# A change to a kernel

A Trainium2 kernel in raw Bass. Each change is traced through the code before it is run; then its result is given, and at the end why.

## The inputs

The reference program's inputs, by name, type and shape:

~~~text
x: float32 [32, 56, 128]
ctx_1024: float32 [32, 1500, 128]
L0_attn_w_qkv: float32 [384, 128]
L0_attn_w_proj: float32 [128, 128]
L0_attn_b_proj: float32 [128]
L0_xattn_wq: float32 [128, 128]
L0_xattn_wk: float32 [128, 128]
L0_xattn_wv: float32 [128, 128]
L0_xattn_w_proj: float32 [128, 128]
L0_xattn_b_proj: float32 [128]
L0_ffn_bn_gamma: float32 [128]
L0_ffn_bn_beta: float32 [128]
L0_ffn_w_q: float32 [2048, 128]
L0_ffn_keys_p: float32 [8, 32, 2, 128]
L0_ffn_down: float32 [8192, 128]
L0_ffn_up: float32 [8192, 128]
~~~

## The kernel

This version passes the check below. Parts that the changes do not touch are left out, as marked.

~~~python
import concourse.bass as bass
from concourse import mybir
from contextlib import ExitStack
F32 = mybir.dt.float32
F16 = mybir.dt.float16
U16 = mybir.dt.uint16
ALU = mybir.AluOpType
ACT = mybir.ActivationFunctionType
AX = mybir.AxisListType
B, T, C = 32, 56, 128
CTX = 1500
HEADS, HD = 16, 8
NH, NK, TOPK = 8, 32, 8
TP = 64
PAIRS = B // 2
AHEAD = 3
LOOPED = PAIRS - 2 * AHEAD
TOK = B * T
VW = 2 * HD + 2
ROWS = 125
NT = CTX // ROWS
BANK = 512
TG = 4
NG = NT // TG
SPREAD = 112
RING = 4
TILE = 128
DUOS = TOK // (2 * TILE)
EXPERTS = NK * NK
U, V = 128, 8
HK = NH * TOPK
NCAND = 20
SPANS = ((0, 1, 8, 0), (1, 1, 4, 8), (2, 2, 2, 12), (4, 4, 1, 16))
LN_EPS = 1e-5
BN_EPS = 1e-5
W_UP = 16384.0
PACK_A = [("wq", C), ("wqs", C), ("wk", C), ("wks", C), ("wv", C), ("wproj", C),
          ("xwq", C), ("xwk", C), ("xwv", C), ("xproj", C), ("ident", C), ("cos", 2 * TP), ("sin", 2 * TP),
          ("slot", 4), ("group", 4), ("bias1", C), ("bias2", C), ("gamma", 1), ("beta", 1)]
PACK_B = [("keys", 2 * NH * NK), ("down", EXPERTS), ("up", EXPERTS)]
def columns(pack):
    at, out = 0, {}
    for name, n in pack:
        out[name] = (at, at + n)
        at += n
    return out, at
class Chain:
    def __init__(self, eng, sem):
        self.eng, self.sem, self.base, self.n = eng, sem, 0, 0
    def did(self, ins):
        ins.then_inc(self.sem, 1)
        self.n += 1
        return ins
    def wait(self, but=0):
        self.eng.wait_ge(self.sem, self.base + self.n - but)
    def wait_apart(self, stand, but=0):
        self.wait(but)
        self.eng.sem_inc(stand, 1)
    def enter(self, i, per_pass):
        self.start, self.per_pass = self.n, per_pass
        self.base = i * per_pass
    def leave(self, passes):
        assert self.n - self.start == self.per_pass, (self.n - self.start, self.per_pass)
        self.n, self.base = self.start + self.per_pass * passes, 0
def decoder_block(nc, x, zeros, ctx, pack_a, pack_b, pack_q, out):
    ca, na = columns(PACK_A)
    cb, nb = columns(PACK_B)
    with ExitStack() as stack:
        def sb(name, shape, dt=F32):
            return stack.enter_context(nc.sbuf_tensor(name, shape, dt))
        def sem(name):
            return stack.enter_context(nc.semaphore(name))
        KA = sb("KA", [128, na])
        KB = sb("KB", [128, nb])
        def wa(name):
            return KA[:, ca[name][0]:ca[name][1]]
        def wb(name):
            return KB[:, cb[name][0]:cb[name][1]]
        ident = wa("ident")
        XA = sb("XA", [128, 4 * PAIRS * C])
        def xpart(n):
            return XA[:, n * PAIRS * C:(n + 1) * PAIRS * C].rearrange("p (a c) -> p a c", c=C)
# ... lines 83 to 98 left out
        CTXF = 2 * NT * C
        ARENA = RING * CTXF + 2 * CTXF + 2 * CTX + NT * 128 + 1536
        AR = sb("AR", [128, ARENA])
        used = [0]
        def take(n):
            at = used[0]
            used[0] += n
            assert used[0] <= ARENA, (used[0], ARENA)
            return AR[:, at:at + n]
        ring = [take(CTXF).rearrange("p (b t c) -> p b t c", b=2, t=NT) for _ in range(RING)]
        after_ring = used[0]
        ctxT = [take(2 * CTX).rearrange("p (b g m) -> p b g m", b=2, g=NG) for _ in range(2)]
        prob2 = [take(CTX) for _ in range(2)]
        prob2T = take(NT * 128).rearrange("p (t n) -> p t n", t=NT)
        q2 = [take(128) for _ in range(2)]
        o2 = take(128)
        oT = take(128)
        used[0] = after_ring
        xc = [take(C) for _ in range(2)]
        xcT = [take(128) for _ in range(2)]
        rope = take(4 * 128)
        rot_q = take(128)
        rot_k = take(128)
        qx = [take(4 * 128).rearrange("p (g n) -> p g n", g=4) for _ in range(2)]
        kx = [take(4 * 128).rearrange("p (g n) -> p g n", g=4) for _ in range(2)]
        prob1 = [take(HEADS * TP).rearrange("p (h k) -> p h k", h=HEADS) for _ in range(2)]
        prob1T = take(HEADS // 2 * 128).rearrange("p (h n) -> p h n", n=128)
        vx = [take(2 * HEADS // 2 * VW).rearrange("p (b h d) -> p b h d", b=2, d=VW) for _ in range(2)]
        att = take(C)
        attT = take(C)
        used[0] = 0
        gelu = take(V * TOK).rearrange("p (v n) -> p v n", v=V)
        pick_u = take(U * TILE // 2).bitcast(F16).rearrange("p (u n) -> p u n", u=U)
        neg1 = sb("neg1", [128, HEADS])
        inv1 = sb("inv1", [128, HEADS])
        max2 = sb("max2", [128, 1])
        nb2 = sb("nb2", [128, 1])
        sum2 = sb("sum2", [128, 2])
        inv2 = sb("inv2", [128, 2])
        bst = sb("bst", [128, 4, 6])
        bmv = sb("bmv", [128, 2])
        bsc = sb("bsc", [128, 4])
# ... lines 141 to 159 left out
        pick_v = sb("pick_v", [128, V, TILE], F16)
        b_hi = sb("b_hi", [128, 2 * V, TILE], F16)
        b_lo = sb("b_lo", [128, 2 * V, TILE], F16)
        act_w = x2[:, :, :].rearrange("p a c -> p (a c)").rearrange("p (t v n) -> p t v n", t=2, v=V)
        iota_v = sb("iota_v", [128, V, TILE], U16)
        iota_c = sb("iota_c", [128, NCAND, HK], U16)
        res = sb("res", [128, 2, C])
        PS = stack.enter_context(nc.psum_tensor("PS", [128, 8, BANK], F32))
        X_BANKS = (5, 6)
        Q_BANKS = (3, 7)
        T_BANKS_0 = ((1, 2),) * 3
        T_BANKS = ((3, 4), (5, 6), (3, 4))
        P_BANKS = (5, 6, 3)
        def bank(n, a=0, b=BANK):
            return PS[:, n, a:b]
        s = {n: sem(n) for n in (
            "x_in ka_in kb_in out_done ctx0 ctx1 ctx2 ctx3 "
            "dve pool apart apart_pool zeros_done folded fold_copied "
            "ln1_var ln1_std xc_ready xcT_psum xcT_ready qk_psum rope_ready rot_q_ready kx_ready qx_ready bias_added "
            "s1_psum s1_read v_psum vx_ready p1_ready p1T_psum p1T_ready o1_psum att_ready attT_psum attT_ready "
            "y1_psum x1_done "
            "ln_var ln_std ln_done t_psum t_copied q2_psum q2_copied q2_ready "
            "cT_psum0 cT_psum1 cT_a cT_d s2_psum m2_ready p2_ready p2T_psum p2T_a p2T_d o2_psum o2_ready o2T_psum oT_ready y2_psum x2_done "
            "bn_var bn_std bn_ready h_psum h_done iota_done "
            "xbn_ready sim_psum sim_read best_ready weight_ready index_ready hit_ready expert_ready "
            "x2s_ready ew_psum ew_copied ew_read picks mix_psum bank_spread mix_copied mixed out_psum res_ready").split()}
        block = stack.enter_context(nc.Block())
        @block.sync
        def _(sp):
            sp.sem_inc(s["out_done"], 16)
            rows_out = out.rearrange("b t c -> (b t) c")
            for b in range(2):
                sp.dma_start(x0[b * TP:b * TP + T, :, :],
                             x.rearrange("(a b) t c -> b t a c", b=2)[b]).then_inc(s["x_in"], 16)
                sp.dma_start(x0[b * TP + T:(b + 1) * TP, :, :], zeros).then_inc(s["x_in"], 16)
            sp.dma_start(KA[:, :], pack_a).then_inc(s["ka_in"], 16)
            sp.dma_start(KB[:, :], pack_b).then_inc(s["kb_in"], 16)
            def load(p, slot):
                src = ctx[bass.ds(2 * p, 2), :, :].rearrange("b (p t) c -> p b t c", t=NT)
                for a, z in ((0, SPREAD), (SPREAD, ROWS)):
                    sp.dma_start(ring[slot][a:z], src[a:z]).then_inc(s[f"ctx{slot}"], 16)
            for p in range(RING):
                load(p, p)
            sp.wait_ge(s["bias_added"], PAIRS)
            sp.dma_start(fwq, pack_q).then_inc(s["kb_in"], 16)
            with sp.Fori(0, PAIRS // RING - 1) as i:
# ... lines 206 to 214 left out
        def _(pool):
            ch = Chain(pool, s["pool"])
            for n in range(2):
                ch.did(nc.gpsimd.memset(prob1[n][:, :, T:TP], 0.0))
                ch.did(nc.gpsimd.memset(vx[n], 0.0))
            ch.wait()
            for n in range(2):
                ch.did(nc.gpsimd.memset(vx[n][0:TP, :, :, 2 * HD:2 * HD + 1], 1.0))
            ch.wait()
            for n in range(2):
                ch.did(nc.gpsimd.memset(vx[n][TP:128, :, :, 2 * HD + 1:VW], 1.0))
            ch.wait()
            pool.sem_inc(s["zeros_done"], 1)
            pool.wait_ge(s["ka_in"], 16)
            pool.wait_ge(s["x_in"], 64)
            def rotate(p, par):
                pool.wait_ge(s["rope_ready"], p + 1)
                pool.sem_inc(s["apart_pool"], 1)
                nc.gpsimd.tensor_tensor(rot_q, rope[:, 0:128], rope[:, 256:384], ALU.add).then_inc(s["rot_q_ready"], 1)
                pool.wait_ge(s["rot_q_ready"], p + 1)
                pool.sem_inc(s["apart_pool"], 1)
                nc.gpsimd.tensor_tensor(qx[par], rot_q.rearrange("p (o n) -> p o n", o=1).to_broadcast([128, 4, 128]),
                                        wa("group").rearrange("p (g o) -> p g o", o=1).to_broadcast([128, 4, 128]), ALU.mult).then_inc(s["qx_ready"], 1)
                nc.gpsimd.tensor_tensor(x1[:, bass.ds(p, 1), :], x0[:, bass.ds(p, 1), :],
                                        wa("bias1").rearrange("p (o c) -> p o c", o=1), ALU.add).then_inc(s["bias_added"], 1)
                pool.wait_ge(s["qx_ready"], p + 1)
                pool.sem_inc(s["apart_pool"], 1)
            rotate(0, 0)
            rotate(1, 1)
            with pool.Fori(1, PAIRS // 2) as i:
                for j in range(2):
                    rotate(2 * i + j, j)
            ch.did(nc.gpsimd.memset(b_hi[:, :, :], 0.0))
            ch.did(nc.gpsimd.memset(b_lo[:, :, :], 0.0))
            ch.did(nc.gpsimd.iota(iota_v[:, :, :], pattern=[[1, V], [0, TILE]], base=0, channel_multiplier=0))
            ch.did(nc.gpsimd.iota(iota_c[:, :, :], pattern=[[1, NCAND], [0, HK]], base=0, channel_multiplier=0))
            ch.did(nc.gpsimd.tensor_copy(ident16[:, :], ident))
            ch.wait()
            pool.sem_inc(s["iota_done"], 1)
            pool.wait_ge(s["q2_copied"], 1)
            for p in range(2):
                nc.gpsimd.tensor_copy(q2[p], q2T[:, p * 128:(p + 1) * 128]).then_inc(s["q2_ready"], 1)
            pool.wait_ge(s["q2_copied"], 4)
            with pool.Fori(0, PAIRS // 2 - 1) as i:
                for j in range(2):
                    pool.wait_ge(s["s2_psum"], 2 * i + (j + 1))
                    pool.sem_inc(s["apart_pool"], 1)
                    nc.gpsimd.tensor_copy(q2[j], q2T[:, bass.ds((2 * i + 2 + j) * 128, 128)]).then_inc(s["q2_ready"], 1)
            def experts(i, t):
                pool.wait_ge(s["index_ready"], 2 * i + (t + 1))
                pool.sem_inc(s["apart_pool"], 1)
                ch.did(nc.gpsimd.tensor_scalar(idf[:, t, 0], idx[:, t, 0], float(NK), 0.0, ALU.mult, ALU.add))
                ch.did(nc.gpsimd.tensor_copy(idf[:, t, 1], idx[:, t, 1]))
                ch.wait()
                for a0, na_, nb_, at in SPANS:
                    ch.did(nc.gpsimd.tensor_tensor(
                        cexp[:, at:at + na_ * nb_, t, :].rearrange("p (a b) h -> p a b h", b=nb_),
                        idf[:, t, 0, :, a0:a0 + na_].rearrange("p h (a o) -> p a o h", o=1).to_broadcast([128, na_, nb_, NH]),
                        idf[:, t, 1, :, 0:nb_].rearrange("p h (o b) -> p o b h", o=1).to_broadcast([128, na_, nb_, NH]), ALU.add))
                ch.wait()
                pool.wait_ge(s["hit_ready"], 2 * i + (t + 1))
                h4 = hit[:, :, t, :].rearrange("p c (h k) -> p c h k", h=NH)
                nc.gpsimd.tensor_tensor(h4, h4, cexp[:, :, t, :].rearrange("p c (h o) -> p c h o", o=1).to_broadcast([128, NCAND, NH, TOPK]),
                                        ALU.mult).then_inc(s["expert_ready"], 1)
            def residual(i):
                for t in range(2):
                    last = nc.gpsimd.tensor_copy(x2s[:, t, :], x2T[:, bass.ds(i * 2 * TILE + t * TILE, TILE)])
                last.then_inc(s["x2s_ready"], 1)
            def mix(i):
                pool.wait_ge(s["mix_copied"], i + 1)
                pool.wait_ge(s["h_done"], (V // 2) * (i + 1))
                pool.sem_inc(s["apart_pool"], 1)
                for t in range(2):
                    nc.gpsimd.tensor_tensor(act_w[:, t], act_w[:, t], gelu[:, :, bass.ds(i * 2 * TILE + t * TILE, TILE)], ALU.mult).then_inc(s["mixed"], 1)
            pool.wait_ge(s["t_copied"], 8)
            residual(0)
            experts(0, 0)
# ... lines 292 to 294 left out
            def duo(i, ahead=True):
                mix(i - 1)
                if ahead:
                    experts(i + 1, 0)
                pool.wait_ge(s["out_psum"], i)
                pool.sem_inc(s["apart_pool"], 1)
                residual(i)
                if ahead:
                    experts(i + 1, 1)
# ... lines 304 to 310 left out
        def within(p):
            return not isinstance(p, int) or 0 <= p < PAIRS
        def after(p, n):
            return not isinstance(p, int) or p >= n
        def before(i, n):
            return not isinstance(i, int) or i + n < DUOS
        def self_attention(eng, step, chain=None, per_pass=0):
            for p in range(-AHEAD, AHEAD):
                step(p, p % 2)
            with eng.Fori(0, LOOPED // 2) as i:
                if chain:
                    chain.enter(i, per_pass)
                for j in range(2):
                    step(2 * i + (AHEAD + j), (AHEAD + j) % 2)
            if chain:
                chain.leave(LOOPED // 2)
            for p in range(AHEAD + LOOPED, PAIRS + 2):
                step(p, p % 2)
        @block.scalar
        def _(act):
            def ctx_copies(p, par, groups=range(NG), banks=T_BANKS):
                for g in groups:
                    act.wait_ge(s["cT_psum1"], NG * p + (g + 1))
                    nc.scalar.activation(ctxT[par][:, 1, g, :], bank(banks[g][1], 0, TG * ROWS), ACT.Copy).then_inc(s["cT_a"], 1)
            def table_ahead(n):
                nc.scalar.activation(spare[:, n:n + 1], ident[:, 0:1], ACT.Sqrt)
            act.wait_ge(s["ln1_var"], 1)
            nc.scalar.activation(rstd[:, :], veps[:, :], ACT.Sqrt).then_inc(s["ln1_std"], 1)
            act.sem_inc(s["res_ready"], 1)
            act.wait_ge(s["zeros_done"], 1)
            def softmax(p, par):
                act.wait_ge(s["s1_read"], p + 1)
                nc.scalar.activation(prob1[par][:, :, 0:T], prob1[par][:, :, 0:T], ACT.Exp, scale=HD ** -0.5).then_inc(s["p1_ready"], 1)
            def att_copy(p):
                act.wait_ge(s["attT_psum"], p + 1)
                nc.scalar.activation(attT, bank(7, 0, 128), ACT.Copy).then_inc(s["attT_ready"], 1)
            def values(p, par):
                act.wait_ge(s["v_psum"], p + 1)
                if after(p, 2):
                    act.wait_ge(s["o1_psum"], p - 1)
                for a in range(2):
                    r = slice(a * TP, (a + 1) * TP)
                    nc.scalar.activation(vx[par][r, :, :, a * HD:(a + 1) * HD], bank(5, 0, 128)[r].rearrange("p (b h d) -> p b h d", b=2, d=HD),
                                         ACT.Copy).then_inc(s["vx_ready"], 1)
            def row_copy(p, par):
                act.wait_ge(s["xcT_psum"], p + 1)
                nc.scalar.activation(xcT[par], bank(6, 256, 384), ACT.Copy).then_inc(s["xcT_ready"], 1)
            def prob_copy(p):
                for g in range(2):
                    act.wait_ge(s["p1T_psum"], 2 * p + (g + 1))
                    nc.scalar.activation(prob1T[:, 4 * g:4 * g + 4, :], bank(3 + g).rearrange("p (h n) -> p h n", h=4), ACT.Copy).then_inc(s["p1T_ready"], 1)
            def step(p, par):
                if within(p - 1):
                    softmax(p - 1, 1 - par)
# ... lines 365 to 384 left out
            def prob_copies(p):
                for g in (0, 2):
                    act.wait_ge(s["p2T_psum"], NG * p + (g + 1))
                    nc.scalar.activation(prob2T[0:ROWS, g * TG:(g + 1) * TG, :],
                                         bank(P_BANKS[g])[0:ROWS, :].rearrange("p (t n) -> p t n", t=TG),
                                         ACT.Copy).then_inc(s["p2T_a"], 1)
            def exps(p, par):
                act.wait_ge(s["m2_ready"], p + 1)
                nc.scalar.activation(prob2[par].rearrange("p (g m) -> p g m", g=NG), PS[:, 0:NG, 0:TG * ROWS], ACT.Exp,
                                     bias=nb2[:, 0:1], scale=0.25, accum_out=sum2[:, par:par + 1]).then_inc(s["p2_ready"], 1)
            def out_copy(p):
                act.wait_ge(s["o2T_psum"], p + 1)
                nc.scalar.activation(oT, bank(7, 128, 256), ACT.Copy).then_inc(s["oT_ready"], 1)
            def rows_copy(g):
                act.wait_ge(s["t_psum"], g + 1)
                nc.scalar.activation(xl2T[:, g * BANK:(g + 1) * BANK], bank(X_BANKS[g % 2]), ACT.Copy).then_inc(s["t_copied"], 1)
            def queries_copy(g):
                act.wait_ge(s["q2_psum"], g + 1)
                nc.scalar.activation(q2T[:, g * BANK:(g + 1) * BANK], bank(Q_BANKS[g % 2]), ACT.Copy).then_inc(s["q2_copied"], 1)
# ... lines 404 to 414 left out
            exps(1, 1)
            def step(p, par):
                out_copy(p - 1)
                ctx_copies(p + 1, 1 - par)
                prob_copies(p)
                exps(p + 1, 1 - par)
# ... lines 421 to 433 left out
            for n, dst in enumerate((x2T, xlT)):
                for g in range(4):
                    act.wait_ge(s["t_psum"], 4 * n + g + 5)
                    nc.scalar.activation(dst[:, g * 448:(g + 1) * 448].rearrange("p (a t) -> p a t", t=T),
                                         bank(4 * n + g).rearrange("p (a t) -> p a t", t=TP)[:, :, 0:T], ACT.Copy).then_inc(s["t_copied"], 1)
            act.wait_ge(s["bn_var"], 1)
            nc.scalar.activation(bsc[:, 1:2], bsc[:, 0:1], ACT.Sqrt).then_inc(s["bn_std"], 1)
            act.wait_ge(s["bn_ready"], 1)
            def normed(i, t):
                act.wait_ge(s["sim_psum"], 2 * i + (t + 1))
                nc.scalar.activation(xbn[:, t, :], xlT[:, bass.ds(i * 2 * TILE + t * TILE, TILE)], ACT.Identity,
                                     scale=bsc[:, 2:3], bias=bsc[:, 3:4]).then_inc(s["xbn_ready"], 1)
            def weights(i, t):
                act.wait_ge(s["best_ready"], 2 * i + (t + 1))
                if after(i, 1) and t == 0:
                    act.wait_ge(s["ew_psum"], i)
                nc.scalar.activation(weight[:, t, :].rearrange("p (h k) -> p h k", h=NH), best[:, t], ACT.Sigmoid).then_inc(s["weight_ready"], 1)
            def mix_copies(i):
                act.wait_ge(s["mix_psum"], i + 2)
                for b in range(4):
                    last = nc.scalar.activation(act_w[:, :, :, b * 32:(b + 1) * 32].rearrange("p t v n -> p (t v) n"),
                                                bank(b).rearrange("p (n w) -> p w n", w=2 * V), ACT.Copy, scale=1.0 / W_UP)
                last.then_inc(s["mix_copied"], 1)
            def rows(i):
                act.wait_ge(s["out_psum"], i + 1)
                act.wait_ge(s["out_done"], 16 * i + 16)
                nc.scalar.activation(res[:, :, :], bank(7, 0, 256).rearrange("p (t c) -> p t c", t=2), ACT.Copy).then_inc(s["res_ready"], 1)
            def gelus(i):
                for r in range(V // 2):
                    act.wait_ge(s["h_psum"], (V // 2) * i + (r + 1))
                    nc.scalar.activation(gelu[:, 2 * r:2 * r + 2, bass.ds(i * 2 * TILE, 2 * TILE)],
                                         bank(6 + r % 2).rearrange("p (v n) -> p v n", v=2), ACT.Gelu).then_inc(s["h_done"], 1)
            def expert_copies(i):
                act.wait_ge(s["ew_psum"], i + 1)
                nc.scalar.activation(eT[:, :], bank(6, 0, 128), ACT.Copy)
                nc.scalar.activation(w_hi[:, :], bank(6, 128, 256), ACT.Copy, scale=W_UP).then_inc(s["ew_copied"], 1)
# ... lines 470 to 497 left out
        def _(dve):
            ch = Chain(dve, s["dve"])
            def variances(done):
                ch.wait()
                for p in range(PAIRS):
                    ch.did(nc.vector.bn_aggr(mv[:, p, :], stats[:, p, :]))
                ch.wait()
                nc.vector.tensor_scalar_add(veps[:, :], mv[:, :, 1], LN_EPS).then_inc(s[done], 1)
            def pair_stats(src, p):
                ch.did(nc.vector.bn_stats(stats[:, bass.ds(p, 1), :].rearrange("p o c -> p (o c)"), src[:, bass.ds(p, 1), :].rearrange("p o c -> p (o c)")))
            def layer_norm(src):
                ch.did(nc.vector.reciprocal(rstd[:, :], rstd[:, :]))
                ch.wait()
                for p in range(PAIRS):
                    last = nc.vector.tensor_scalar(xn_[:, p, :], src[:, p, :], mv[:, p, 0:1], rstd[:, p:p + 1], ALU.subtract, ALU.mult)
                    if p % 4 == 3:
                        last.then_inc(s["ln_done"], 1)
                    else:
                        last.then_inc(s["dve"], 1)
                        ch.n += 1
            def ctx_copies(p, par, groups=range(NG), banks=T_BANKS):
                for g in groups:
                    dve.wait_ge(s["cT_psum0"], NG * p + (g + 1))
                    nc.vector.tensor_copy(ctxT[par][:, 0, g, :], bank(banks[g][0], 0, TG * ROWS)).then_inc(s["cT_d"], 1)
            dve.wait_ge(s["x_in"], 64)
            for p in range(PAIRS):
                ch.did(nc.vector.bn_stats(stats[:, p, :], x0[:, p, :]))
            variances("ln1_var")
            dve.wait_ge(s["ln1_std"], 1)
            ch.did(nc.vector.reciprocal(rstd[:, :], rstd[:, :]))
            ch.wait()
            dve.wait_ge(s["ka_in"], 16)
            def normed(p, par):
                nc.vector.tensor_scalar(xc[par], x0[:, bass.ds(p, 1), :].rearrange("p o c -> p (o c)"), mv[:, bass.ds(p, 1), 0],
                                        rstd[:, bass.ds(p, 1)], ALU.subtract, ALU.mult).then_inc(s["xc_ready"], 1)
            def rotate(p, par):
                dve.wait_ge(s["qk_psum"], p + 1)
                if after(p, 1):
                    dve.wait_ge(s["rot_q_ready"], p)
                nc.vector.tensor_tensor(rope.rearrange("p (t r n) -> p t r n", t=2, r=2), bank(0).rearrange("p (t r n) -> p t r n", t=2, r=2),
                                        KA[:, ca["cos"][0]:ca["sin"][1]].rearrange("p (t o n) -> p t o n", t=2, o=1).to_broadcast([128, 2, 2, 128]),
                                        ALU.mult).then_inc(s["rope_ready"], 1)
                dve.wait_ge(s["rope_ready"], p + 1)
                if after(p, 1):
                    dve.wait_ge(s["kx_ready"], p)
                ch.did(nc.vector.tensor_tensor(rot_k, rope[:, 128:256], rope[:, 384:512], ALU.add))
                ch.wait()
                nc.vector.tensor_tensor(kx[par], rot_k.rearrange("p (o n) -> p o n", o=1).to_broadcast([128, 4, 128]),
                                        wa("slot").rearrange("p (g o) -> p g o", o=1).to_broadcast([128, 4, 128]), ALU.mult).then_inc(s["kx_ready"], 1)
            def softmax(p, par):
                dve.wait_ge(s["s1_psum"], p + 1)
                S = PS[:, 1:3, :].rearrange("p b (h k) -> p (b h) k", k=TP)[:, :, 0:T]
                ch.did(nc.vector.tensor_reduce(neg1[:, :], S, AX.X, ALU.max, negate=True))
                ch.wait()
                nc.vector.tensor_tensor(prob1[par][:, :, 0:T], S, neg1[:, :].rearrange("p (h o) -> p h o", o=1).to_broadcast([128, HEADS, T]),
                                        ALU.add).then_inc(s["s1_read"], 1)
            def normalise1(p):
                dve.wait_ge(s["o1_psum"], p + 1)
                o = bank(6, 0, HEADS // 2 * VW).rearrange("p (h d) -> p h d", d=VW)
                ch.did(nc.vector.reciprocal(inv1[:, :].rearrange("p (h a) -> p h a", a=2), o[:, :, 2 * HD:VW]))
                ch.wait()
                nc.vector.tensor_tensor(att.rearrange("p (h a d) -> p h a d", a=2, d=HD), o[:, :, 0:2 * HD].rearrange("p h (a d) -> p h a d", a=2),
                                        inv1[:, :].rearrange("p (h a o) -> p h a o", a=2, o=1).to_broadcast([128, HEADS // 2, 2, HD]),
                                        ALU.mult).then_inc(s["att_ready"], 1)
            def residual1(p):
                dve.wait_ge(s["y1_psum"], p + 1)
                dve.wait_ge(s["bias_added"], p + 1)
                nc.vector.tensor_tensor(x1[:, bass.ds(p, 1), :], bank(7, 128, 256).rearrange("p (o n) -> p o n", o=1),
                                        x1[:, bass.ds(p, 1), :], ALU.add).then_inc(s["x1_done"], 1)
                dve.wait_ge(s["x1_done"], p + 1)
                pair_stats(x1, p)
            def step(p, par):
                if within(p - 2):
                    normalise1(p - 2)
                if within(p + 1):
                    rotate(p + 1, 1 - par)
                if within(p + 3):
                    normed(p + 3, 1 - par)
                if within(p):
                    softmax(p, par)
                if isinstance(p, int) and p >= PAIRS:
                    ctx_copies(0, 0, (p - PAIRS,), T_BANKS_0)
                if within(p - 2):
                    residual1(p - 2)
            self_attention(dve, step, ch, 2 * 4)
            variances("ln_var")
            def maximum(p):
                dve.wait_ge(s["s2_psum"], p + 1)
                ch.did(nc.vector.tensor_reduce(max2[:, :], PS[:, 0:NG, 0:TG * ROWS], AX.XY, ALU.max))
                ch.wait()
                nc.vector.tensor_scalar_mul(nb2[:, :], max2[:, :], -0.25).then_inc(s["m2_ready"], 1)
            def prob_copy(p, par):
                dve.wait_ge(s["p2_ready"], p + 1)
                nc.vector.reciprocal(inv2[:, par:par + 1], sum2[:, par:par + 1]).then_inc(s["dve"], 1)
                ch.n += 1
                dve.wait_ge(s["p2T_psum"], NG * p + 2)
                nc.vector.tensor_copy(prob2T[0:ROWS, TG:2 * TG, :],
                                      bank(P_BANKS[1])[0:ROWS, :].rearrange("p (t n) -> p t n", t=TG)).then_inc(s["p2T_d"], 1)
            def residual(p, par):
                dve.wait_ge(s["y2_psum"], p + 1)
                nc.vector.tensor_tensor(x2[:, bass.ds(p, 1), :], bank(7, 256, 384).rearrange("p (o n) -> p o n", o=1),
                                        x1[:, bass.ds(p, 1), :], ALU.add).then_inc(s["x2_done"], 1)
                dve.wait_ge(s["x2_done"], p + 2)
                pair_stats(x2, p)
            def normalise(p, par):
                dve.wait_ge(s["o2_psum"], p + 1)
                nc.vector.tensor_scalar(o2, bank(7, 0, 128), inv2[:, par:par + 1], None, ALU.mult).then_inc(s["o2_ready"], 1)
            ctx_copies(0, 0, (2,), T_BANKS_0)
            dve.wait_ge(s["ln_std"], 1)
            layer_norm(x1)
            dve.wait_ge(s["ln_done"], 4)
            ch.did(nc.vector.tensor_tensor(x1, x1, wa("bias2").rearrange("p (o c) -> p o c", o=1).to_broadcast([128, PAIRS, C]), ALU.add))
            ch.wait()
            dve.sem_inc(s["x2_done"], 1)
            maximum(0)
            ctx_copies(1, 1)
            prob_copy(0, 0)
            maximum(1)
            def step(p, par):
                normalise(p - 1, 1 - par)
                ctx_copies(p + 1, 1 - par)
                residual(p - 1, 1 - par)
                prob_copy(p, par)
                maximum(p + 1)
# ... lines 622 to 637 left out
            for g in range(4):
                dve.wait_ge(s["t_copied"], 8 + g + 1)
                ch.did(nc.vector.bn_stats(bst[:, g, :], xlT[:, g * 448:(g + 1) * 448]))
            ch.wait()
            ch.did(nc.vector.bn_aggr(bmv[:, :], bst[:, :, :].rearrange("p a b -> p (a b)")))
            ch.wait()
            nc.vector.tensor_scalar_add(bsc[:, 0:1], bmv[:, 1:2], BN_EPS).then_inc(s["bn_var"], 1)
            dve.wait_ge(s["bn_std"], 1)
            ch.did(nc.vector.reciprocal(bsc[:, 0:1], bsc[:, 1:2]))
            ch.wait()
            ch.did(nc.vector.tensor_tensor(bsc[:, 2:3], bsc[:, 0:1], wa("gamma"), ALU.mult))
            ch.wait()
            ch.did(nc.vector.tensor_tensor(bsc[:, 0:1], bmv[:, 0:1], bsc[:, 2:3], ALU.mult))
            ch.wait()
            nc.vector.tensor_tensor(bsc[:, 3:4], wa("beta"), bsc[:, 0:1], ALU.subtract).then_inc(s["bn_ready"], 1)
            dve.sem_inc(s["sim_read"], 2)
            def best_keys(i, t):
# ... lines 655 to 661 left out
                def places(a):
                    for h in range(NH):
                        ch.did(nc.vector.max_index(i_t[:, a, h, :], v_t[:, a, h, :], sim[:, a, h, :]))
# ... lines 665 to 668 left out
                places(0)
                ch.wait(but=NH)
                for a0, na_, nb_, at in SPANS:
                    ch.did(nc.vector.tensor_tensor(
# ... lines 673 to 677 left out
                for h in range(NH):
                    ch.did(nc.vector.max(best[:, t, h, :], cand[:, t, h, :]))
                ch.wait(but=NH)
                dve.sem_inc(s["sim_read"], 1)
                dve.sem_inc(s["index_ready"], 1)
                ch.wait_apart(s["apart"])
                dve.sem_inc(s["best_ready"], 1)
                for h in range(NH):
                    ch.did(nc.vector.max_index(pos[:, t, h, :], best[:, t, h, :], cand[:, t, h, :]))
                ch.wait()
                if after(i, 1):
                    dve.wait_ge(s["ew_psum"], i)
# ... lines 690 to 692 left out
            def picks(i):
# ... lines 694 to 697 left out
                dve.wait_ge(s["mix_psum"], i + 1)
                ch.wait()
                dve.sem_inc(s["ew_read"], 1)
                ch.did(nc.vector.tensor_tensor(pick_v[:, :, :], ev[:, :].rearrange("p (o n) -> p o n", o=1).to_broadcast([128, V, TILE]),
                                               iota_v[:, :, :], ALU.is_equal))
                ch.did(nc.vector.tensor_tensor(eu8[:, :, :], eu[:, :].rearrange("p (o n) -> p o n", o=1).to_broadcast([128, V, TILE]),
                                               iota_v[:, :, :], ALU.bitwise_xor))
                ch.wait()
                for t in range(2):
                    for dst, w in ((b_hi, w_hi), (b_lo, w_lo)):
# ... lines 708 to 710 left out
                for a in range(U // V):
                    ch.did(nc.vector.tensor_single_scalar(pick_u[:, a * V:(a + 1) * V, :], eu8[:, :, :], a * V, op=ALU.is_equal))
                ch.wait()
                dve.sem_inc(s["picks"], 1)
            dve.wait_ge(s["iota_done"], 1)
            for t in range(2):
                best_keys(0, t)
            def duo(i):
                best_keys(i + 1, 0)
                picks(i)
                best_keys(i + 1, 1)
# ... lines 722 to 728 left out
            for b in range(4):
                dve.wait_ge(s["bank_spread"], b + 1)
                for t in range(2):
                    n0 = (DUOS - 1) * 2 * TILE + t * TILE + b * 32
                    last = nc.vector.scalar_tensor_tensor(
                        act_w[:, t, :, b * 32:(b + 1) * 32], bank(b).rearrange("p (n t v) -> p t v n", t=2, v=V)[:, t], 1.0 / W_UP,
                        gelu[:, :, n0:n0 + 32], ALU.mult, ALU.mult)
                    last.then_inc(s["mixed" if b == 3 else "dve"], 1)
                    ch.n += b < 3
                if b == 2:
                    ch.wait()
        @block.tensor
        def _(pe):
# ... lines 742 to 744 left out
            def projections(p, par):
                pe.wait_ge(s["xcT_ready"], p + 1)
                if after(p, 1):
                    pe.wait_ge(s["rope_ready"], p)
                for n, w in enumerate(("wq", "wk", "wqs", "wks")):
                    last = mm(bank(0, n * 128, n * 128 + 128), wa(w), xcT[par], **one)
                last.then_inc(s["qk_psum"], 1)
            def turn1(p):
                pe.wait_ge(s["att_ready"], p + 1)
                if after(p, 1):
                    pe.wait_ge(s["x1_done"], p)
                nc.tensor.transpose(bank(7, 0, 128), att, ident).then_inc(s["attT_psum"], 1)
            def values(p, par):
                if after(p, 1):
                    pe.wait_ge(s["vx_ready"], 2 * p)
                for b in range(2):
                    for a in range(2):
                        last = mm(bank(5, b * 64, b * 64 + 64)[a * TP:(a + 1) * TP, :], xcT[par][:, b * TP:(b + 1) * TP],
                                  wa("wv")[:, a * 64:a * 64 + 64], **one)
                last.then_inc(s["v_psum"], 1)
            def turn_rows(p, par):
                pe.wait_ge(s["xc_ready"], p + 1)
                if after(p, 5):
                    pe.wait_ge(s["att_ready"], p - 3)
                nc.tensor.transpose(bank(6, 256, 384), xc[par], ident).then_inc(s["xcT_psum"], 1)
            def scores1(p, par, half):
                if half == 0:
                    pe.wait_ge(s["qx_ready"], p + 1)
                    pe.wait_ge(s["kx_ready"], p + 1)
                    if after(p, 1):
                        pe.wait_ge(s["s1_read"], p)
                for g in (2 * half, 2 * half + 1):
                    for b in range(2):
                        o = PS[b * TP:(b + 1) * TP, 1 + g // 2, (g % 2) * 256:(g % 2) * 256 + 256].rearrange("p (h k) -> p h k", k=TP)[:, :, 0:T]
                        last = mm(o, qx[par][:, g, b * TP:(b + 1) * TP], kx[par][:, :, b * TP:b * TP + T], **one)
                if half:
                    last.then_inc(s["s1_psum"], 1)
            def project1(p):
                pe.wait_ge(s["attT_ready"], p + 1)
                mm(bank(7, 128, 256), attT, wa("wproj"), **one).then_inc(s["y1_psum"], 1)
            def prob_transposes(p, par):
                pe.wait_ge(s["p1_ready"], p + 1)
                for h in range(HEADS // 2):
                    last = nc.tensor.transpose(bank(3 + h // 4, (h % 4) * 128, (h % 4) * 128 + 128),
                                               prob1[par][:, 2 * h:2 * h + 2, :].rearrange("p h k -> p (h k)"), ident)
                    if h % 4 == 3:
                        last.then_inc(s["p1T_psum"], 1)
            def products1(p, par):
                pe.wait_ge(s["xcT_ready"], min(p + 4, PAIRS) if isinstance(p, int) else p + 4)
                pe.wait_ge(s["vx_ready"], 2 * p + 2)
                for h in range(HEADS // 2):
                    if h % 4 == 0:
                        pe.wait_ge(s["p1T_ready"], 2 * p + (1 + h // 4))
                    for b in range(2):
                        last = mm(bank(6, h * VW, (h + 1) * VW)[b * TP:(b + 1) * TP, :],
                                  prob1T[:, h, b * TP:(b + 1) * TP], vx[par][:, b, h, :], **one)
                last.then_inc(s["o1_psum"], 1)
            def arrived(slot, use):
                pe.wait_ge(s[f"ctx{slot}"], 32 * use)
            def fold_projections():
                pe.wait_ge(s["rope_ready"], PAIRS)
                mm(bank(0, 0, 128), wa("xwq"), wa("xwk"), **one).then_inc(s["folded"], 1)
                mm(bank(0, 128, 256), wa("xwv"), wa("xproj"), **one).then_inc(s["folded"], 1)
            def fold_keys(n0, n1):
                pe.wait_ge(s["kb_in"], 32)
                for n in range(n0, n1):
                    last = mm(bank(4, n * NK, (n + 1) * NK), fwq[:, n * C:(n + 1) * C], wb("keys")[:, n * NK:(n + 1) * NK], **one)
                if n1 == 2 * NH:
                    last.then_inc(s["folded"], 1)
            def ctx_transposes(p, slot, groups=range(NG), banks=T_BANKS):
                for g in groups:
                    for b in range(2):
                        if banks is T_BANKS_0:
                            if g:
                                pe.wait_ge(s["cT_d" if b == 0 else "cT_a"], g)
                        elif g == 2:
                            pe.wait_ge(s["cT_d" if b == 0 else "cT_a"], NG * p + 1)
                        for k in range(TG):
                            last = nc.tensor.transpose(bank(banks[g][b], k * ROWS, (k + 1) * ROWS), ring[slot][0:ROWS, b, g * TG + k, :],
                                                       ident[0:ROWS, 0:ROWS])
                        last.then_inc(s[f"cT_psum{b}"], 1)
            def step(p, par):
                if isinstance(p, int) and p == PAIRS:
                    fold_projections()
                    arrived(0, 1)
                    pe.wait_ge(s["s1_read"], PAIRS)
                    ctx_transposes(0, 0, (0,), T_BANKS_0)
                if within(p + 1):
# ... lines 833 to 852 left out
            def scores(p, par):
                pe.wait_ge(s["q2_ready"], p + 1)
                for g in range(NG):
                    pe.wait_ge(s["cT_d"], NG * p + (g + 1))
                    pe.wait_ge(s["cT_a"], NG * p + (g + 1))
                    for b in range(2):
                        last = mm(PS[b * TP:(b + 1) * TP, g, 0:TG * ROWS], q2[par][:, b * TP:(b + 1) * TP], ctxT[par][:, b, g, :], **one)
                last.then_inc(s["s2_psum"], 1)
            def products(p, par, slot):
                pe.wait_ge(s["p2_ready"], p + 1)
                for g in range(NG):
# ... lines 864 to 868 left out
                for g in range(NG):
                    if g == 1:
                        pe.wait_ge(s["p2T_d"], p + 1)
                    else:
                        pe.wait_ge(s["p2T_a"], 2 * p + (1 if g == 0 else 2))
                    for t in range(g * TG, (g + 1) * TG):
                        for b in range(2):
# ... lines 876 to 878 left out
            def turn(p):
                pe.wait_ge(s["o2_ready"], p + 1)
                nc.tensor.transpose(bank(7, 128, 256), o2, ident).then_inc(s["o2T_psum"], 1)
            def project(p):
                pe.wait_ge(s["oT_ready"], p + 1)
                mm(bank(7, 256, 384), oT, Wvp[:, :], **one).then_inc(s["y2_psum"], 1)
            ctx_transposes(0, 0, (2,), T_BANKS_0)
            pe.wait_ge(s["fold_copied"], 2)
            pe.wait_ge(s["x1_done"], PAIRS)
            def turn_four(g):
                pe.wait_ge(s["ln_done"], g + 1)
                if g >= 2:
                    pe.wait_ge(s["t_copied"], g - 1)
                for a in range(4):
                    last = nc.tensor.transpose(bank(X_BANKS[g % 2], a * 128, a * 128 + 128), xn_[:, 4 * g + a, :], ident)
                last.then_inc(s["t_psum"], 1)
            def queries(g):
                pe.wait_ge(s["t_copied"], g + 1)
                if g >= 2:
                    pe.wait_ge(s["q2_copied"], g - 1)
                mm(bank(Q_BANKS[g % 2]), A2[:, :], xl2T[:, g * BANK:(g + 1) * BANK], **one).then_inc(s["q2_psum"], 1)
            turn_four(0)
            queries(0)
# ... lines 902 to 912 left out
            products(0, 0, 0)
            def step(p, par, slot, use):
                arrived((slot + 1) % RING, use)
                ctx_transposes(p + 1, (slot + 1) % RING, (0,))
                turn(p - 1)
                ctx_transposes(p + 1, (slot + 1) % RING, (1, 2))
                project(p - 1)
                scores(p + 1, 1 - par)
                pe.wait_ge(s["x2_done"], p + 1)
                products(p, par, slot)
# ... lines 923 to 961 left out
            def key_scores(i, t):
                pe.wait_ge(s["xbn_ready"], 2 * i + (t + 1))
                pe.wait_ge(s["sim_read"], 2 * i + (t + 1))
                mm(bank(4 + t), xbn[:, t, :], Wsim[:, :], **one).then_inc(s["sim_psum"], 1)
            def expert_transposes(i):
                pe.wait_ge(s["expert_ready"], 2 * i + 2)
                if after(i, 1):
                    pe.wait_ge(s["h_done"], (V // 2) * i - 1)
                for n in range(NCAND):
                    mm(bank(6, 0, 128), hit[:, n, :, :].rearrange("p t k -> p (t k)"), ident16[:, :], start=n == 0, stop=n == NCAND - 1)
                pe.wait_ge(s["weight_ready"], 2 * i + 2)
                nc.tensor.transpose(bank(6, 128, 256), weight[:, :, :].rearrange("p t k -> p (t k)"), ident).then_inc(s["ew_psum"], 1)
            def spread(i, by_bank=False):
                pe.wait_ge(s["picks"], i + 1)
                if after(i, 1):
                    pe.wait_ge(s["mix_copied"], i)
                for n in range(TILE):
                    o = bank(n // 32, (n % 32) * 16, (n % 32) * 16 + 16)
                    mm(o, pick_u[:, :, n], b_hi[:, :, n], start=True, stop=False)
                    last = mm(o, pick_u[:, :, n], b_lo[:, :, n], start=False, stop=True)
                    if by_bank and n % 32 == 31:
                        last.then_inc(s["bank_spread"], 1)
                if not by_bank:
                    last.then_inc(s["mix_psum"], 1)
            def gather(i):
                pe.wait_ge(s["x2s_ready"], i + 1)
                pe.wait_ge(s["h_done"], (V // 2) * (i + 1))
                pe.wait_ge(s["res_ready"], i + 1)
                for t in range(2):
                    o = bank(7, t * 128, t * 128 + 128)
                    mm(o, x2s[:, t, :], ident, start=True, stop=False)
                    pe.wait_ge(s["mixed"], 2 * i + (t + 1))
                    for v in range(V):
                        last = mm(o, act_w[:, t, v, :], wb("up")[:, v * C:(v + 1) * C], start=False, stop=v == V - 1)
                last.then_inc(s["out_psum"], 1)
            def duo(i):
                expert_transposes(i)
                if before(i, 1):
                    key_scores(i + 1, 1)
                if after(i, 1):
                    gather(i - 1)
                if before(i, 2):
                    key_scores(i + 2, 0)
                hidden(i)
                spread(i, by_bank=not before(i, 1))
# ... lines 1007 to 1012 left out
                    duo(2 * i + (1 + j))
            duo(DUOS - 2)
            duo(DUOS - 1)
            gather(DUOS - 1)
def constants():
    import numpy as np
    p = np.arange(128)
    inv = (1.0 / 10000.0 ** (np.arange(0, HD, 2, dtype=np.float32) / np.float32(HD))).astype(np.float32)
    ang = np.arange(T, dtype=np.float32)[None, :] * inv[(p % HD) // 2][:, None]
    cos = np.zeros((128, 2, TP), np.float32)
    sin = np.zeros((128, 2, TP), np.float32)
    cos[:, :, :T] = np.cos(ang)[:, None, :]
    sin[:, :, :T] = np.where(p % 2 == 0, -1.0, 1.0)[:, None, None] * np.sin(ang)[:, None, :]
    four = np.arange(4)
    return {
        "ident": np.eye(128, dtype=np.float32),
        "cos": cos.reshape(128, 2 * TP).astype(np.float32), "sin": sin.reshape(128, 2 * TP).astype(np.float32),
        "slot": ((p // HD % 4)[:, None] == four).astype(np.float32),
        "group": ((p // 32)[:, None] == four).astype(np.float32),
    }
def kernel(**inputs):
    import numpy as np
    import concourse.bacc as bacc
    from concourse.bass_utils import run_bass_kernel_spmd
    a = {k: np.asarray(v) for k, v in inputs.items()}
    qkv = a["L0_attn_w_qkv"]
    swapped = qkv.reshape(3 * C // 2, 2, C)[:, ::-1].reshape(3 * C, C)
    row = lambda b: np.broadcast_to(b[None, :], (128, C))
    cols = {
        "wq": qkv[:C].T, "wqs": swapped[:C].T, "wk": qkv[C:2 * C].T, "wks": swapped[C:2 * C].T,
        "wv": qkv[2 * C:].reshape(HEADS // 2, 2, HD, C).transpose(1, 0, 2, 3).reshape(C, C).T,
        "wproj": a["L0_attn_w_proj"].T,
        "xwq": a["L0_xattn_wq"].T, "xwk": a["L0_xattn_wk"].T, "xwv": a["L0_xattn_wv"].T, "xproj": a["L0_xattn_w_proj"],
        "bias1": row(a["L0_attn_b_proj"]), "bias2": row(a["L0_xattn_b_proj"]),
        "gamma": a["L0_ffn_bn_gamma"][:, None], "beta": a["L0_ffn_bn_beta"][:, None],
        "keys": a["L0_ffn_keys_p"].transpose(3, 2, 0, 1).reshape(C, -1),
        "down": a["L0_ffn_down"][:EXPERTS].reshape(U, V, C).transpose(2, 1, 0).reshape(C, -1),
        "up": a["L0_ffn_up"][:EXPERTS].reshape(U, V * C),
        **constants(),
    }
    arrays = {
        "x": np.ascontiguousarray(a["x"]), "zeros": np.zeros((TP - T, PAIRS, C), np.float32), "ctx": np.ascontiguousarray(a["ctx_1024"]),
        "pack_a": np.ascontiguousarray(np.concatenate([cols[n] for n, _ in PACK_A], axis=1)),
        "pack_b": np.ascontiguousarray(np.concatenate([cols[n] for n, _ in PACK_B], axis=1)),
        "pack_q": np.ascontiguousarray(a["L0_ffn_w_q"].reshape(2 * NH, C, C).transpose(1, 0, 2).reshape(C, -1)),
    }
    nc = bacc.Bacc("TRN2", target_bir_lowering=False, num_devices=1)
    args = [nc.dram_tensor(n, v.shape, mybir.dt.from_np(v.dtype), kind="ExternalInput").ap() for n, v in arrays.items()]
    out = nc.dram_tensor("out", (B, T, C), F32, kind="ExternalOutput").ap()
    decoder_block(nc, *args, out)
    r = run_bass_kernel_spmd(nc, [arrays], core_ids=[0])
    return r.results[0]["out"]
~~~

## The check

Each version is built for the chip and then run in the instruction-level simulator with its race detector on. The run must end, and the outputs must be finite and agree with the reference within bounds. A version can fail by a data race, a semaphore race, a deadlock, NaN or inf, wrong values, a read of memory that it has not written, or a refusal by the build. The simulator fills memory that was never written with NaN and refuses most reads of bytes that still belong to an earlier tile.

## Change 1, to the kernel above

~~~diff
--- before.py
+++ after.py
@@ -36,7 +36,7 @@
 W_UP = 16384.0
 PACK_A = [("wq", C), ("wqs", C), ("wk", C), ("wks", C), ("wv", C), ("wproj", C),
           ("xwq", C), ("xwk", C), ("xwv", C), ("xproj", C), ("ident", C), ("cos", 2 * TP), ("sin", 2 * TP),
-          ("slot", 4), ("group", 4), ("bias1", C), ("bias2", C), ("gamma", 1), ("beta", 1)]
+          ("slot", 4), ("bias1", C), ("bias2", C), ("gamma", 1), ("beta", 1)]
 PACK_B = [("keys", 2 * NH * NK), ("down", EXPERTS), ("up", EXPERTS)]
 def columns(pack):
     at, out = 0, {}
@@ -117,9 +117,8 @@
         xc = [take(C) for _ in range(2)]
         xcT = [take(128) for _ in range(2)]
         rope = take(4 * 128)
-        rot_q = take(128)
+        rot_q = [take(128) for _ in range(2)]
         rot_k = take(128)
-        qx = [take(4 * 128).rearrange("p (g n) -> p g n", g=4) for _ in range(2)]
         kx = [take(4 * 128).rearrange("p (g n) -> p g n", g=4) for _ in range(2)]
         prob1 = [take(HEADS * TP).rearrange("p (h k) -> p h k", h=HEADS) for _ in range(2)]
         prob1T = take(HEADS // 2 * 128).rearrange("p (h n) -> p h n", n=128)
@@ -175,7 +174,7 @@
         s = {n: sem(n) for n in (
             "x_in ka_in kb_in out_done ctx0 ctx1 ctx2 ctx3 "
             "dve pool apart apart_pool zeros_done folded fold_copied "
-            "ln1_var ln1_std xc_ready xcT_psum xcT_ready qk_psum rope_ready rot_q_ready kx_ready qx_ready bias_added "
+            "ln1_var ln1_std xc_ready xcT_psum xcT_ready qk_psum rope_ready rot_q_ready kx_ready bias_added "
             "s1_psum s1_read v_psum vx_ready p1_ready p1T_psum p1T_ready o1_psum att_ready attT_psum attT_ready "
             "y1_psum x1_done "
             "ln_var ln_std ln_done t_psum t_copied q2_psum q2_copied q2_ready "
@@ -230,15 +229,9 @@
             def rotate(p, par):
                 pool.wait_ge(s["rope_ready"], p + 1)
                 pool.sem_inc(s["apart_pool"], 1)
-                nc.gpsimd.tensor_tensor(rot_q, rope[:, 0:128], rope[:, 256:384], ALU.add).then_inc(s["rot_q_ready"], 1)
-                pool.wait_ge(s["rot_q_ready"], p + 1)
-                pool.sem_inc(s["apart_pool"], 1)
-                nc.gpsimd.tensor_tensor(qx[par], rot_q.rearrange("p (o n) -> p o n", o=1).to_broadcast([128, 4, 128]),
-                                        wa("group").rearrange("p (g o) -> p g o", o=1).to_broadcast([128, 4, 128]), ALU.mult).then_inc(s["qx_ready"], 1)
+                nc.gpsimd.tensor_tensor(rot_q[par], rope[:, 0:128], rope[:, 256:384], ALU.add).then_inc(s["rot_q_ready"], 1)
                 nc.gpsimd.tensor_tensor(x1[:, bass.ds(p, 1), :], x0[:, bass.ds(p, 1), :],
                                         wa("bias1").rearrange("p (o c) -> p o c", o=1), ALU.add).then_inc(s["bias_added"], 1)
-                pool.wait_ge(s["qx_ready"], p + 1)
-                pool.sem_inc(s["apart_pool"], 1)
             rotate(0, 0)
             rotate(1, 1)
             with pool.Fori(1, PAIRS // 2) as i:
@@ -769,14 +762,15 @@
                 nc.tensor.transpose(bank(6, 256, 384), xc[par], ident).then_inc(s["xcT_psum"], 1)
             def scores1(p, par, half):
                 if half == 0:
-                    pe.wait_ge(s["qx_ready"], p + 1)
+                    pe.wait_ge(s["rot_q_ready"], p + 1)
                     pe.wait_ge(s["kx_ready"], p + 1)
                     if after(p, 1):
                         pe.wait_ge(s["s1_read"], p)
                 for g in (2 * half, 2 * half + 1):
                     for b in range(2):
                         o = PS[b * TP:(b + 1) * TP, 1 + g // 2, (g % 2) * 256:(g % 2) * 256 + 256].rearrange("p (h k) -> p h k", k=TP)[:, :, 0:T]
-                        last = mm(o, qx[par][:, g, b * TP:(b + 1) * TP], kx[par][:, :, b * TP:b * TP + T], **one)
+                        r = slice(g * 4 * HD, (g + 1) * 4 * HD)
+                        last = mm(o, rot_q[par][r, b * TP:(b + 1) * TP], kx[par][r, :, b * TP:b * TP + T], **one)
                 if half:
                     last.then_inc(s["s1_psum"], 1)
             def project1(p):
@@ -1028,7 +1022,6 @@
         "ident": np.eye(128, dtype=np.float32),
         "cos": cos.reshape(128, 2 * TP).astype(np.float32), "sin": sin.reshape(128, 2 * TP).astype(np.float32),
         "slot": ((p // HD % 4)[:, None] == four).astype(np.float32),
-        "group": ((p // 32)[:, None] == four).astype(np.float32),
     }
 def kernel(**inputs):
     import numpy as np
~~~

### Trace

1. The diff, hunk by hunk.
   - PACK_A loses "group", so `na` drops by 4 columns.
   - In the arena's second layout, `rot_q` becomes two 128-column buffers and `qx` (2 x 512 columns) goes. Everything after `rot_k` moves.
   - Semaphore `qx_ready` goes.
   - Pool `rotate` loses the masked product into `qx`, two waits and two `apart_pool` increments. It writes `rot_q[par]`.
   - PE `scores1` waits on `rot_q_ready` and contracts 32 partitions, `r = slice(g * 4 * HD, (g + 1) * 4 * HD)`, of `rot_q[par]` and `kx[par]`. Outputs stay in banks 1 and 2.
   - `constants` loses "group", which matches the pack.

2. Names. `cols` is joined through PACK_A, so host and device columns agree; "cos" and "sin" stay adjacent and precede the cut. No printed line still uses `qx` or `qx_ready`. Part of PE `step` is left out and is not guessed at.

3. Arithmetic. `kx[row, s, k]` is `rot_k` where `row // 8 % 4 == s`. Old `qx[:, g]` kept rows with `row // 32 == g`, so the 128-row sum had nonzero terms only in rows 32g..32g+31. With HD = 8, `r` is 0:32, 32:64, 64:96, 96:128 for g = 0..3. Head 4g+s still gets its eight rows. Output is 64 partitions by 4 x 56 columns, unchanged. The values are equal.

4. First read of `rot_q`. Pool writes all 128 columns and partitions and increments `rot_q_ready`; PE waits for p+1. At p=0 it waits for 1, at p=15 for 16. The increment sits on the producing instruction, so the data is there.

5. Can Pool overwrite `rot_q[par]` while PE still reads it? Pool at p=2 writes buffer 0 after `rope_ready` >= 3. DVE raises that in `rotate(2)`, in its step 1, after step 0's `softmax(0)` waited for `s1_psum` >= 1. That count comes from the last matmul of `scores1(0)`, and matmuls complete in program order. For p=8 the chain needs `s1_psum` >= 7, for p=15 it needs 14. The reuse is closed by `dve.wait_ge(s["s1_psum"], p + 1)`.

6. Pool waits that left. The wait on `rot_q_ready` guarded the read of `rot_q` by the next Pool instruction; that instruction is gone. The wait on `qx_ready` preceded the next pass. The remaining `x1` add shares no bytes with `rot_q`, and the old wait never covered that add. DVE still reads `rot_q_ready` >= p before rewriting `rope`. The counter has one incrementer, and rope p+1 follows count p, so no wait can be met by a different increment. `apart_pool` is waited on by no printed line.

7. The moved arena. Columns from `after_ring`: `rot_q` 1024-1280, `rot_k` 1280-1408, `kx` 1408-2432, `prob1[0]` 2432-3456, `prob1[1]` 3456-4480, `prob1T` 4480-5504, `vx` 5504-6080, `att` and `attT` 6080-6336. The first layout has `ctxT[0]` 0-3000, `ctxT[1]` 3000-6000, `prob2[0]` 6000-7500. The total shrinks by 896 columns. `ctxT[0]` now reaches into `prob1[0]`, which it did not before.

8. Do the early `ctxT[0]` copies hit live data? At p=16 PE waits for `s1_read` >= 16 before the first transposes, so all `scores1` reads of `kx` and `rot_q` are over. ACT's b=1 pieces are 1500-2000, 2000-2500 and 2500-3000; only the last two touch `prob1[0]`, whose last user is p=14. DVE's `normalise1(14)` sits in its step 16 and needs `o1_psum` >= 15, and `products1(14)` needs the copies of the transposed probabilities, hence `prob_transposes(14)`. ACT itself performs `prob_copy(14)` after waiting for `p1T_psum` 30; where it stands against the context copy lies in left-out lines of ACT's `step`. The printed chain gives no failure.

9. Later aliases. `ctxT[1]` is copied from transposes issued after the self-attention loop, so PE order puts them behind `products1(15)`, the last reader of `prob1T` and `vx`. `prob2[0]` is written after `m2_ready`, later than `project1(15)`. These overlaps close too.

10. Legality of the operands. Both start at partition 32g, and 0/32/64/96 are listed by the Trainium skill's TensorE page as row positions. Output starts at partition 0 or 64. N is 224, below 512. Nothing printed gives a refusal.

11. Now the array's placement. Formerly each matmul used all 128 rows. Now each g has its own row tile. Issue order in half 0 is (g0,b0), (g0,b1), (g1,b0), (g1,b1), all with `1 + g // 2` = bank 1: g0 in columns 0-255, g1 in 256-511. Half 1 does the same with rows 64 and 96 in bank 2. Can row tiles 0 and 32 be writing bank 1 together? The TensorE page says that matmuls in distinct row groups run concurrently, starting about 4 ns apart, though they finish in order. No wait lies between g0 and g1.

12. Do disjoint columns rescue it? The Trainium skill's PSUM page says different row tiles may not access one bank at the same time, that software must synchronise them, and that two such writes into one bank and quadrant raise a collision at 4 or more fp32 columns. (g0,b0) and (g1,b0) both write partitions 0-63 of bank 1, 224 columns each. (g0,b1) between them uses the other column half, so it need not hold (g1,b0) back. The same pair occurs with b=1, and in bank 2 with g=2 and g=3. Completion in program order does not separate overlapping streams, and the `s1_read` wait stands ahead of g0, not between g0 and g1. This question stays open in the code.

13. Forecast. Data flow, reuse of `rot_q` and arithmetic hold. The fault met first, already at p=0, is the unordered pair of row tiles in one bank and quadrant, a PSUM bank conflict. The remaining doubt is whether the simulator's detector tracks row tiles of one engine; if it does not, the version would likely pass.

Verdict before the run: it fails with a data race (chance of passing: 36 in 100).

### Result

The version failed with a data race.

~~~text
PsumBankConflict: PSUM bank conflict (core 0): PE WRITE(PS) and the earlier PE WRITE(PS) both use PSUM bank 1, partitions 0-31, and nothing orders them: the earlier instruction is PE instruction #15 and engine PE is only synchronized with PE instructions through #6. PSUM collision: two Tensor Engine matmuls from different row tiles (stationary operands at SBUF partitions 0 and 32, tiling mode 32x64) write the same PSUM bank quadrant (partitions 0-63 and 0-63) without ordering. The PE array runs different row tiles of one tiling mode concurrently; on trn2 this is NRT error 1004 (PSUM_COLLISION) at 4 or more fp32 columns per matmul and silently wrong sums at 1-2 columns.
Prior Instruction I-2529 :  PE Matmult wait:S[kx_ready]>=1 out=[dt.float32@PS_set+512:[[4096, 64], [64, 4], [1, 56]]] in=[dt.float32@AR_set+13696:[[24504, 32], [128, 4], [1, 56]], dt.float32@AR_set+13312:[[24504, 32], [1, 64]]] start_tensor_calc=True stop_tensor_calc=True tile_size=(32, 64) tile_position=(0, 0) 
Current Instruction I-2531 :  PE Matmult out=[dt.float32@PS_set+768:[[4096, 64], [64, 4], [1, 56]]] in=[dt.float32@AR_set+797824:[[24504, 32], [128, 4], [1, 56]], dt.float32@AR_set+797440:[[24504, 32], [1, 64]]] start_tensor_calc=True stop_tensor_calc=True tile_size=(32, 64) tile_position=(32, 0) 
~~~

## Trying a fix

Step 12 found it. I-2529 is (g0, b0) at `PS_set+512`, tile position (0, 0); I-2531 is (g1, b0) at `PS_set+768`, position (32, 0). Both write bank 1, partitions 0-63, unordered. PE needs a completion wait before each odd g; g3 in bank 2 repeats the slip.

~~~diff
--- before.py
+++ after.py
@@ -176,5 +176,5 @@
             "dve pool apart apart_pool zeros_done folded fold_copied "
             "ln1_var ln1_std xc_ready xcT_psum xcT_ready qk_psum rope_ready rot_q_ready kx_ready bias_added "
-            "s1_psum s1_read v_psum vx_ready p1_ready p1T_psum p1T_ready o1_psum att_ready attT_psum attT_ready "
+            "s1_psum s1_rows s1_read v_psum vx_ready p1_ready p1T_psum p1T_ready o1_psum att_ready attT_psum attT_ready "
             "y1_psum x1_done "
             "ln_var ln_std ln_done t_psum t_copied q2_psum q2_copied q2_ready "
@@ -768,8 +768,12 @@
                         pe.wait_ge(s["s1_read"], p)
                 for g in (2 * half, 2 * half + 1):
+                    if g % 2:
+                        pe.wait_ge(s["s1_rows"], 2 * p + (1 + half))
                     for b in range(2):
                         o = PS[b * TP:(b + 1) * TP, 1 + g // 2, (g % 2) * 256:(g % 2) * 256 + 256].rearrange("p (h k) -> p h k", k=TP)[:, :, 0:T]
                         r = slice(g * 4 * HD, (g + 1) * 4 * HD)
                         last = mm(o, rot_q[par][r, b * TP:(b + 1) * TP], kx[par][r, :, b * TP:b * TP + T], **one)
+                    if g % 2 == 0:
+                        last.then_inc(s["s1_rows"], 1)
                 if half:
                     last.then_inc(s["s1_psum"], 1)
~~~

The b=1 matmul of each even g raises the new counter on completion, and PE waits for 2p+1 in half 0 and 2p+2 in half 1 before the odd g. Across pairs `s1_read` already orders the banks. Each wait's increment is issued earlier on PE, so no deadlock arises if the left-out lines of `step` likely call both halves once per pair, in order. The moved arena, which the first fault may have hidden, is the larger risk. Chance of passing: 84 in 100.

The patched version passed the check.

The run confirms that ordering g1 behind g0, and g3 behind g2, meets the check, and that no second fault shows in the moved arena; the patched version was not run on a chip. The patch cures the fault. It gives up any overlap of the two row tiles within a half, and (g1, b0) also waits for (g0, b1), whose quadrants it does not share. The call order of the halves was a guess at left-out lines of `step`.

## Why change 1 failed

The deciding rule is in the Trainium skill's PSUM page: different row tiles of one tiling mode of TensorE may not write one PSUM bank quadrant at the same time, and software must order them. Before the change `qx` zeroed the other rows and all 128 partitions were contracted, so every group started at partition 0 in one row tile.

The fault is one of the chip too: that page reports error 1004 at 4 or more columns. This kernel on a chip: not run.

The trace in hindsight. Steps 11 and 12 decided it, and both hold.

Step 8 left the order of ACT's `prob_copy(14)` to left-out lines. Step 9's "issued after the self-attention loop" also leans on lines not printed.

The failing run settles step 13's doubt: the checker does track row tiles of one engine. The pass of the patched version, which keeps the two `rot_q` buffers, the moved arena and the reduced contraction, is consistent with steps 3 to 9.

To carry over. When a change narrows a matmul's contraction to a slice of the partitions, check whether matmuls of one tiling mode whose operands start in different row tiles write the same PSUM bank and quadrant with no semaphore wait or explicit drain between them, even at disjoint columns.
